# Start-up reordering of the attention/MoE kernel: earlier load of the second batch, part of the rope tables moved to ScalarE, the first norm split into more stages, router column preparation moved later

A Trainium2 kernel in Tile, reviewed for correctness before it was run.

## The reference

~~~python
import numpy as np
import jax
import jax.numpy as jnp
def _softmax(x, axis=-1):
    return jax.nn.softmax(x, axis=axis)
def _gelu(x):
    return jax.nn.gelu(x, approximate=True)
def _silu(x):
    return jax.nn.silu(x)
def _sigmoid(x):
    return jax.nn.sigmoid(x)
def _layernorm(x, axis=-1, eps=1e-05):
    m = jnp.mean(x, axis=axis, keepdims=True)
    v = jnp.var(x, axis=axis, keepdims=True)
    return (x - m) / jnp.sqrt(v + eps)
def _scatter_add(tgt, idx, src, axis=0):
    return tgt.at[idx].add(src)
def _segment_sum(src, seg, n):
    return jax.ops.segment_sum(src, seg, n)
kernel_name = 'mk_seq_preln_d1_jaxref_r8_f1b352'
def setup_inputs(seed: int=0):
    np.random.seed(seed)
    _w = jnp.asarray
    def _L0_attn_setup():
        import jax, jax.numpy as jnp
        import numpy as np
        import math
        S = 128
        EPS = 1e-05
        def _rope_seq(x):
            B, L, two, s = x.shape
            half = s // 2
            pos = jnp.arange(L, dtype=jnp.float32)[:, None]
            inv_freq = 10000.0 ** (jnp.arange(half, dtype=jnp.float32) / half)
            sinusoid = pos[..., None] * inv_freq[None, None, :]
            sin = jnp.sin(sinusoid)
            cos = jnp.cos(sinusoid)
            x1, x2 = jnp.split(x, 2, axis=-1)
            return jnp.concatenate([x1 * cos - x2 * sin, x2 * cos + x1 * sin], axis=-1)
        key = jax.random.key(seed)
        ks = jax.random.split(key, 8)
        B, L, D = (8, 128, 128)
        E = 2 * D
        x = jax.random.normal(ks[0], (B, L, D), dtype=jnp.float32)
        g = jnp.ones((1,), dtype=jnp.float32)
        uv_w = jax.random.normal(ks[1], (2 * E + S, D), dtype=jnp.float32) * 0.02
        gamma = jax.random.uniform(ks[2], (2, S), dtype=jnp.float32)
        beta = jax.random.uniform(ks[3], (2, S), dtype=jnp.float32)
        w_rel = jax.random.uniform(ks[4], (2 * L - 1,), dtype=jnp.float32)
        o_w = jax.random.normal(ks[5], (D, E), dtype=jnp.float32) * 0.02
        res_scale = jnp.ones((D,), dtype=jnp.float32)
        return {'x': x, 'g': g, 'uv_w': uv_w, 'gamma': gamma, 'beta': beta, 'w_rel': w_rel, 'o_w': o_w, 'res_scale': res_scale}
    _L0_attn_in = _L0_attn_setup()
    def _L0_ffn_setup():
        import jax, jax.numpy as jnp
        import numpy as np
        B, S, H, F, E, K = (4, 512, 128, 512, 8, 2)
        LN_EPS = 1e-05
        key = jax.random.key(seed)
        kx, kr, k1, k2 = jax.random.split(key, 4)
        x = jax.random.normal(kx, (B, S, H), dtype=jnp.float32)
        gamma = jnp.ones((H,), jnp.float32)
        beta = jnp.zeros((H,), jnp.float32)
        Wr = jax.random.normal(kr, (H, E), jnp.float32) * 0.02
        br = jnp.zeros((E,), jnp.float32)
        W1 = jax.random.normal(k1, (E, H, F), jnp.float32) * (1.0 / np.sqrt(H))
        b1 = jnp.zeros((E, F), jnp.float32)
        W2 = jax.random.normal(k2, (E, F, H), jnp.float32) * (1.0 / np.sqrt(F))
        b2 = jnp.zeros((E, H), jnp.float32)
        return {'x': x, 'gamma': gamma, 'beta': beta, 'Wr': Wr, 'br': br, 'W1': W1, 'b1': b1, 'W2': W2, 'b2': b2}
    _L0_ffn_in = _L0_ffn_setup()
    _d = {'L0_attn_x': _L0_attn_in['x'], 'L0_attn_g': _L0_attn_in['g'], 'L0_attn_uv_w': _L0_attn_in['uv_w'], 'L0_attn_gamma': _L0_attn_in['gamma'], 'L0_attn_beta': _L0_attn_in['beta'], 'L0_attn_w_rel': _L0_attn_in['w_rel'], 'L0_attn_o_w': _L0_attn_in['o_w'], 'L0_attn_res_scale': _L0_attn_in['res_scale'], 'L0_ffn_gamma': _L0_ffn_in['gamma'], 'L0_ffn_beta': _L0_ffn_in['beta'], 'L0_ffn_Wr': _L0_ffn_in['Wr'], 'L0_ffn_br': _L0_ffn_in['br'], 'L0_ffn_W1': _L0_ffn_in['W1'], 'L0_ffn_b1': _L0_ffn_in['b1'], 'L0_ffn_W2': _L0_ffn_in['W2'], 'L0_ffn_b2': _L0_ffn_in['b2']}
    _x0 = _d['L0_attn_x']
    _d['L0_attn_x'] = jax.random.normal(jax.random.fold_in(jax.random.key(seed), 1), (8, 512, 128), dtype=_x0.dtype)
    del _x0
    return _d
def reference(L0_attn_x, L0_attn_g, L0_attn_uv_w, L0_attn_gamma, L0_attn_beta, L0_attn_w_rel, L0_attn_o_w, L0_attn_res_scale, L0_ffn_gamma, L0_ffn_beta, L0_ffn_Wr, L0_ffn_br, L0_ffn_W1, L0_ffn_b1, L0_ffn_W2, L0_ffn_b2):
    def _L0_attn_ref(x, g, uv_w, gamma, beta, w_rel, o_w, res_scale):
        import jax, jax.numpy as jnp
        import numpy as np
        import math
        S = 128
        EPS = 1e-05
        def _rope_seq(x):
            B, L, two, s = x.shape
            half = s // 2
            pos = jnp.arange(L, dtype=jnp.float32)[:, None]
            inv_freq = 10000.0 ** (jnp.arange(half, dtype=jnp.float32) / half)
            sinusoid = pos[..., None] * inv_freq[None, None, :]
            sin = jnp.sin(sinusoid)
            cos = jnp.cos(sinusoid)
            x1, x2 = jnp.split(x, 2, axis=-1)
            return jnp.concatenate([x1 * cos - x2 * sin, x2 * cos + x1 * sin], axis=-1)
        B, L, D = x.shape
        E = (uv_w.shape[0] - S) // 2
        sqrt_s = math.sqrt(S)
        norm = jnp.linalg.norm(x, axis=-1, keepdims=True) * D ** (-0.5)
        xn = x / jnp.maximum(norm, EPS) * g
        uv = jax.nn.silu(xn @ uv_w.T)
        u = uv[..., :E]
        v = uv[..., E:2 * E]
        base = uv[..., 2 * E:]
        base = base[:, :, None, :] * gamma[None, None] + beta
        base = _rope_seq(base)
        q = base[:, :, 0]
        k = base[:, :, 1]
        qk = jnp.einsum('bis,bjs->bij', q, k)
        idx = jnp.arange(L)[None, :] - jnp.arange(L)[:, None] + (L - 1)
        qk = qk + w_rel[idx][None]
        kernel = jnp.square(jax.nn.relu(qk / sqrt_s))
        out = u * jnp.einsum('bij,bje->bie', kernel, v)
        out = out @ o_w.T
        return x * res_scale + out
    def _L0_ffn_ref(x, gamma, beta, Wr, br, W1, b1, W2, b2):
        import jax, jax.numpy as jnp
        import numpy as np
        B, S, H, F, E, K = (4, 512, 128, 512, 8, 2)
        LN_EPS = 1e-05
        residual = x
        mu = jnp.mean(x, axis=-1, keepdims=True)
        var = jnp.var(x, axis=-1, keepdims=True)
        xn = (x - mu) * jax.lax.rsqrt(var + LN_EPS) * gamma + beta
        probs = jax.nn.softmax(xn @ Wr + br, axis=-1)
        scores, idx = jax.lax.top_k(probs, K)
        def expert_fn(w):
            W1_e, b1_e, W2_e, b2_e = w
            return jax.nn.relu(xn @ W1_e + b1_e) @ W2_e + b2_e
        full = jax.lax.map(expert_fn, (W1, b1, W2, b2))
        full = jnp.moveaxis(full, 0, 2)
        c = jnp.einsum('ef,efh->eh', jax.nn.relu(b1), W2) + b2
        c_total = c.sum(axis=0)
        sel_full = jnp.take_along_axis(full, idx[..., None], axis=2)
        c_sel = c[idx]
        output = jnp.sum(scores[..., None] * (sel_full - c_sel + c_total), axis=2)
        return residual + output
    x = L0_attn_x
    x = x + _L0_attn_ref(_layernorm(x, axis=-1), L0_attn_g, L0_attn_uv_w, L0_attn_gamma, L0_attn_beta, L0_attn_w_rel, L0_attn_o_w, L0_attn_res_scale)
    x = x + _L0_ffn_ref(_layernorm(x, axis=-1), L0_ffn_gamma, L0_ffn_beta, L0_ffn_Wr, L0_ffn_br, L0_ffn_W1, L0_ffn_b1, L0_ffn_W2, L0_ffn_b2)
    return x
_drawn_inputs = setup_inputs
def setup_inputs(seed=0):
    import zlib
    import numpy as np
    out = dict(_drawn_inputs(seed))
    spreads = {'L0_attn_res_scale': (1.0, 0.2),
     'L0_ffn_gamma': (1.0, 0.2),
     'L0_ffn_beta': (0.0, 0.1),
     'L0_ffn_br': (0.0, 0.1),
     'L0_ffn_b1': (0.0, 0.1),
     'L0_ffn_b2': (0.0, 0.1)}
    factors = {}
    for name, (base, spread) in spreads.items():
        noise = np.random.default_rng([zlib.crc32(name.encode()), seed]).standard_normal(out[name].shape)
        drawn = base * np.exp(spread * noise) if base else spread * noise
        out[name] = jnp.asarray(drawn.astype(out[name].dtype))
    for name, factor in factors.items():
        out[name] = (out[name] * factor).astype(out[name].dtype)
    return out
~~~

## The kernel before

This version passed the check below.

Parts that the change does not touch are left out, as marked.

~~~python
import math
from contextlib import ExitStack
from functools import partial
import numpy as np
import concourse.bass as bass
import concourse.tile as tile
from concourse import mybir
from concourse._compat import with_exitstack
from concourse.masks import make_identity
F32 = mybir.dt.float32
BF16 = mybir.dt.bfloat16
I32 = mybir.dt.int32
AF = mybir.ActivationFunctionType
ALU = mybir.AluOpType
AX = mybir.AxisListType
PSUM = bass.MemoryType.PSUM
ENG = mybir.EngineType
P = 128
T = 256
PLANS = (2, 6)
def _blocks(B, L):
    return 2 ** int(math.log2(B * L // T) + 1)
def _slots(B, L, NE):
    whole = 2 * B * L // T - _planned(PLANS[1] - 1, L, NE)
    order = []
    for i in range(whole):
        order.append((2, i))
        if i < NE - 1:
            order.append((1, i))
    return order
def _planned(b, L, NE):
# ... lines 32 to 73 left out
):
    nc = tc.nc
    B, L, D = x.shape
    E = owT.shape[0]
    NE = wr.shape[1]
    F = (we.shape[2] * P) // (2 * P + 1)
    NFC = F // P
    NT = L // P
    NEC = E // P
    BW = 2 * L - P
    EPS = 1e-5
    N = B * L
    J = T // P
    BLOCKS = _blocks(B, L)
    SH = int(math.log2(T))
    PAY = D + 1
    DR = D + NE
    const = ctx.enter_context(tc.tile_pool(name="const", bufs=1))
    io = ctx.enter_context(tc.tile_pool(name="io", bufs=3))
    work = ctx.enter_context(tc.tile_pool(name="work", bufs=2))
    small = ctx.enter_context(tc.tile_pool(name="small", bufs=3))
    dram = ctx.enter_context(
        tc.tile_pool(name="dram", bufs=1, space=bass.MemoryType.DRAM)
    )
    ps = ctx.enter_context(tc.tile_pool(name="ps", bufs=4, space=PSUM))
    ps_h = ctx.enter_context(tc.tile_pool(name="ps_h", bufs=2, space=PSUM))
    ps_f = ctx.enter_context(tc.tile_pool(name="ps_f", bufs=2, space=PSUM))
    runs = [[], [(None, None)]]
    def pool(ins, group=None):
        if group is None or group != runs[1][-1][0]:
            runs[0], runs[1] = runs[1], []
        for _, other in runs[0]:
            if other is None:
                continue
            tc.add_manual_dep(
                ins.ins,
                other.name,
                mybir.DependencyInfo(
                    mybir.DependencyClass.NoSync, mybir.DependencyReason.DATA
                ),
                reason="order",
            )
        runs[1].append((group, ins.ins))
        return ins
    def ordered(ins, after):
        for other in after:
            tc.add_manual_dep(
                ins,
                other.name,
                mybir.DependencyInfo(
                    mybir.DependencyClass.Sync, mybir.DependencyReason.DATA
                ),
                reason="all of the rows",
            )
    side = []
    def drip(n):
        while n > 0 and side:
            if next(side[0], side) is side:
                side.pop(0)
            else:
                n -= 1
    def drip_all():
        drip(1 << 30)
    waiting = {"rows": [], "ys": []}
    def scatter(group):
        i = waiting[group].pop(0)()
        return i
    def pace(ins):
        for group in ("rows", "ys"):
            if waiting[group]:
                ordered(scatter(group), [ins.ins])
                return
    def scatter_all(group, leave=0):
        while len(waiting[group]) > leave:
            scatter(group)
    grouped = {"rows": [], "ys": []}
    def apart(ins, group, after=(), beside=()):
        if grouped[group]:
            tc.declare_no_dep(
                ins, group=group, keep=[*after, *beside], reason="other rows"
            )
        tc.add_to_no_dep_group(group, ins)
        grouped[group].append(ins)
        ordered(ins, after)
    x1_all = const.tile([P, B * NT, DR], F32, name="x1_all")
    def load_x(b):
        t = x1_all[:, b * NT : (b + 1) * NT, :D]
        nc.sync.dma_start(t, x[b].rearrange("(c p) d -> p c d", p=P))
        return t
    nc.scalar.preload_act_table(AF.Silu)
    xs = [load_x(0)]
    BASE = 2 * E + 2 * NE
    uv_sb = const.tile([D, BASE + P], F32, name="uv_sb")
    nc.sync.dma_start(uv_sb[:, BASE:], uvT[:, 2 * E :])
    cos_sb = work.tile([P, L], F32, tag="sc", name="cos_sb")
    nc.sync.dma_start(cos_sb, cosT)
    sin_sb = work.tile([P, L], F32, tag="sc", name="sin_sb")
    nc.sync.dma_start(sin_sb, sinT)
    gb_sb = const.tile([P, 8], F32, name="gb_sb")
    nc.scalar.dma_start(gb_sb, gbcols)
    g_sb = const.tile([P, 1], F32, name="g_sb")
    nc.scalar.dma_start(g_sb, g.to_broadcast([P, 1]))
    wr_sb = const.tile([D, NE], F32, name="wr_sb")
    nc.scalar.dma_start(wr_sb, wr)
    fgb_sb = const.tile([P, 3], F32, name="fgb_sb")
    nc.scalar.dma_start(fgb_sb, fgb)
    xs.append(load_x(1))
    nc.sync.dma_start(uv_sb[:, : 2 * E], uvT[:, : 2 * E])
    bias_sb = const.tile([P, BW], F32, name="bias_sb")
    nc.sync.dma_start(bias_sb, rel)
    rs_sb = const.tile([P, D], F32, name="rs_sb")
    nc.sync.dma_start(rs_sb, res_scale.to_broadcast([P, D]))
    for b in range(2, B):
        xs.append(load_x(b))
    rb1 = const.tile([P, NE, NFC], F32, name="rb1")
    nc.sync.dma_start(rb1, b1T)
    ow_sb = const.tile([P, NEC, DR], F32, name="ow_sb")
    nc.sync.dma_start(ow_sb[:, :, :D], owT.rearrange("(c p) d -> p c d", p=P))
    own_sb = work.tile([P, E], F32, tag="xl", name="own_sb")
    nc.sync.dma_start(own_sb, ow)
    br_sb = const.tile([P, NE], F32, name="br_sb")
    nc.sync.dma_start(br_sb, br.to_broadcast([P, NE]))
    cst_sb = const.tile([P, cst.shape[1]], F32, name="cst_sb")
    nc.sync.dma_start(cst_sb, cst)
    ids_sb = const.tile([P, N // P, 2], I32, name="ids_sb")
    nc.sync.dma_start(ids_sb, ids)
    b2_sb = const.tile([NE, D], F32, name="b2_sb")
    nc.sync.dma_start(b2_sb, b2)
    def cc(name):
        at, n = consts[name]
        return cst_sb[:, at : at + n]
    ident = const.tile([P, P], F32, name="ident")
    make_identity(nc, ident)
    ones = const.tile([P, P], F32, name="ones")
    nc.vector.memset(ones, 1.0)
    ones_bf = const.tile([P, P], BF16, name="ones_bf")
    nc.vector.memset(ones_bf, 1.0)
    seen0 = const.tile([P, NE], BF16, name="seen0")
    nc.vector.memset(seen0, 0.0)
    mhalf = const.tile([P, 2 * B * NT], F32, name="mhalf")
    nc.vector.memset(mhalf, -0.5)
    WE_BUFS = 7
    no_rows = const.tile([P, NT, PAY], F32, name="no_rows")
    pool(nc.gpsimd.memset(no_rows, 0.0))
    pool(nc.gpsimd.memset(no_rows[:, :, D:].bitcast(I32), 2 * N))
    rows = dram.tile([T + NE * BLOCKS * T, PAY], F32, name="rows")
    by_expert = rows[T:, :].rearrange("(e r) d -> e r d", e=NE)
    ys = dram.tile([2 * N, D], F32, name="ys")
    lg_all = const.tile([P, B * NT, NE], F32, name="lg_all")
    mv_all = const.tile([P, B * NT, 2], F32, name="mv_all")
    top_all = const.tile([P, 2, B * NT], F32, name="top_all")
    gc = const.tile([P, 2, L], F32, name="gc")
    gs = const.tile([P, 2, L], F32, name="gs")
    gb = const.tile([P, 2, L], F32, name="gb")
    def swapped_tables():
        for j in range(2):
            pool(
                nc.gpsimd.tensor_scalar(
                    gs[:, j], sin_sb, gb_sb[:, 2 + j : 3 + j], None, ALU.mult
                )
            )
    def rope_tables():
        for j in range(2):
            nc.vector.tensor_scalar(
                gc[:, j], cos_sb, gb_sb[:, j : j + 1], None, ALU.mult
            )
        for j in range(2):
            nc.vector.tensor_scalar(
                gb[:, j], cos_sb, gb_sb[:, 4 + j : 5 + j], None, ALU.mult
            )
            nc.vector.scalar_tensor_tensor(
                gb[:, j], sin_sb, gb_sb[:, 6 + j : 7 + j], gb[:, j], ALU.mult, ALU.add
            )
    def moments(mv, src, name):
        st = small.tile([P, NT, 6], F32, tag="st", name=f"st_{name}")
        for c in range(NT):
            ins = nc.vector.bn_stats(st[:, c, :], src[:, c, :])
            if c % 2:
                pace(ins)
            drip(1)
        for c in range(NT):
            nc.vector.bn_aggr(mv[:, c, :], st[:, c, :])
    norms = {}
    mv_a = const.tile([P, B * NT, 2], F32, name="mv_a")
    def attention_norms(batches):
        at, n = batches[0] * NT, len(batches) * NT
        mean, var = mv_a[:, at : at + n, 0], mv_a[:, at : at + n, 1]
        name = f"n{batches[0]}"
        sc = const.tile([P, 2, n], F32, name=f"sc_{name}")
        nc.vector.tensor_scalar(sc[:, 1], var, EPS**3, None, ALU.max)
        nc.vector.tensor_scalar(sc[:, 0], var, EPS, None, ALU.add)
        flat = sc.rearrange("p k n -> p (k n)")
        pool(nc.gpsimd.tensor_tensor(flat, flat, mhalf[:, : 2 * n], ALU.pow))
        yield
        of = const.tile([P, 2, n], F32, name=f"of_{name}")
        for k in (1, 0):
            nc.vector.scalar_tensor_tensor(
                of[:, k], mean, -1.0, sc[:, k], ALU.mult, ALU.mult
            )
        back = const.tile([P, 2, n], F32, name=f"back_{name}")
        nc.vector.reciprocal(back[:, 0], sc[:, 1])
        nc.vector.tensor_tensor(back[:, 1], back[:, 0], sc[:, 0], ALU.mult)
        for i, b in enumerate(batches):
            norms[b] = [t[:, :, i * NT : (i + 1) * NT] for t in (sc, of, back)]
        yield
    def first_norm():
        mean, var = mv_a[:, :NT, 0], mv_a[:, :NT, 1]
        sc = const.tile([P, 2, NT], F32, name="sc_first")
        nc.vector.tensor_scalar(sc[:, 1], var, EPS**3, None, ALU.max)
        pool(nc.gpsimd.tensor_tensor(sc[:, 1], sc[:, 1], mhalf[:, :NT], ALU.pow))
        nc.vector.tensor_scalar(sc[:, 0], var, EPS, None, ALU.add)
        pool(nc.gpsimd.tensor_tensor(sc[:, 0], sc[:, 0], mhalf[:, :NT], ALU.pow))
        router_scaled()
        xn = work.tile([P, NT, D], F32, tag="xn", name="xn_first")
        for c in range(NT):
            nc.vector.tensor_scalar(
                xn[:, c],
                xs[0][:, c],
                mean[:, c : c + 1],
                sc[:, 1, c : c + 1],
                ALU.subtract,
                ALU.mult,
            )
        A[0]["xn"] = xn
        of = const.tile([P, 2, NT], F32, name="of_first")
        back = const.tile([P, 2, NT], F32, name="back_first")
        yield
        nc.vector.scalar_tensor_tensor(
            of[:, 0], mean, -1.0, sc[:, 0], ALU.mult, ALU.mult
        )
        nc.vector.reciprocal(back[:, 0], sc[:, 1])
        nc.vector.tensor_tensor(back[:, 1], back[:, 0], sc[:, 0], ALU.mult)
        norms[0] = (sc, of, back)
        yield
    def scaled(dst, src, scale, offset):
        for c in range(NT):
            nc.scalar.activation(
                dst[:, c],
                src(c),
                AF.Identity,
                bias=offset[:, c : c + 1],
                scale=scale[:, c : c + 1],
            )
    w = small.tile([P, NE], F32, tag="rest", name="router")
    mean_of = work.tile([P, P], F32, tag="ua", name="mean_of")
    nc.vector.memset(mean_of, 1.0 / D)
    def router_scaled():
        nc.vector.tensor_scalar(w, wr_sb, fgb_sb[:, 0:1], None, ALU.mult)
        nc.vector.tensor_scalar(beta, ones, fgb_sb[:, 1:2], None, ALU.mult)
    def router_columns():
        pm = ps_f.tile([P, NE], F32, tag="pf", name="pmean")
        nc.tensor.matmul(pm, mean_of, w, start=True, stop=True)
        W = uv_sb[:, 2 * E : 2 * E + NE]
        nc.vector.tensor_tensor(W, w, pm, ALU.subtract)
        nc.vector.tensor_scalar(
            uv_sb[:, 2 * E + NE : BASE], W, fgb_sb[:, 2:3], None, ALU.mult
        )
    beta = work.tile([P, P], F32, tag="pay", name="beta", bufs=3)
    def router_out():
        pw = ps_f.tile([P, NEC + 1, NE], F32, tag="pf", name="prouter")
        W = uv_sb[:, 2 * E : 2 * E + NE]
        for c in range(NEC):
            nc.tensor.matmul(
                pw[:, c], own_sb[:, c * P : (c + 1) * P], W, start=True, stop=True
            )
        nc.tensor.matmul(pw[:, NEC], beta, wr_sb, start=True, stop=True)
        nc.vector.tensor_copy(ow_sb[:, :, D:], pw[:, :NEC])
        nc.vector.tensor_tensor(br_sb, br_sb, pw[:, NEC], ALU.add)
    A = [dict() for _ in range(B)]
    def normed(b):
        sc, of, _ = norms[b]
        xn = work.tile([P, NT, D], F32, tag="xn", name=f"xn_{b}")
        scaled(xn, lambda c: xs[b][:, c, :], sc[:, 1], of[:, 1])
        A[b]["xn"] = xn
    def lined(b):
        sc, of, _ = norms[b]
        xl = work.tile([P, NT, D], F32, tag="xl", name=f"xl_{b}")
        scaled(xl, lambda c: xs[b][:, c, :], sc[:, 0], of[:, 0])
        A[b]["xl"] = xl
    def over_experts(t):
        return t.unsqueeze(2).to_broadcast([P, NT, NE])
    def over_tokens(t):
        return t.unsqueeze(1).to_broadcast([P, NT, NE])
    def residual(b):
        lx, back = A[b]["lx"], norms[b][2]
        t = lx.rearrange("p n (k e) -> p n k e", k=2)
        pool(
            nc.gpsimd.tensor_tensor(
                t,
                t,
                back.rearrange("p k n -> p n k")
                .unsqueeze(3)
                .to_broadcast([P, NT, 2, NE]),
                ALU.mult,
            )
        )
        e = work.tile([P, NT, DR], F32, tag="xr", name=f"xr_{b}")
        pool(
            nc.gpsimd.tensor_tensor(
                e[:, :, D:], lx[:, :, :NE], lx[:, :, NE:], ALU.add
            )
        )
        xr = e[:, :, :D]
        pool(
            nc.gpsimd.tensor_tensor(
                xr,
                A[b]["xl"],
                rs_sb.unsqueeze(1).to_broadcast([P, NT, D]),
                ALU.mult,
            )
        )
        pool(nc.gpsimd.tensor_tensor(xr, xr, xs[b], ALU.add))
        A[b]["xr"] = e
    def transposed(src, name, home=ps, tag="ps"):
        pt = home.tile([P, L], F32, tag=tag, name=f"pt_{name}")
        for c in range(NT):
            nc.tensor.transpose(pt[:, c * P : (c + 1) * P], src(c), ident)
        return pt
    def turned(b):
        pt = transposed(lambda c: A[b]["xn"][:, c, :], f"a{b}")
        xnT = work.tile([P, L], F32, tag="xnT", name=f"xnT_{b}")
        nc.scalar.copy(xnT, pt)
        A[b]["xnT"] = xnT
    def projected(b, col, name, home=ps, tag="ps"):
        pp = home.tile([P, L], F32, tag=tag, name=name)
# ... lines 399 to 402 left out
    def base(b):
        pb = projected(b, BASE, f"pb_{b}", ps_f, "pf")
        bT = work.tile([P, L], F32, tag="bT", name=f"bT_{b}")
        nc.scalar.activation(bT, pb, AF.Silu, scale=g_sb)
        bsT = work.tile([P, L], F32, tag="bsT", name=f"bsT_{b}")
        h = P // 2
        nc.scalar.activation(bsT[:h], pb[h:], AF.Silu, scale=g_sb[h:])
        nc.scalar.activation(bsT[h:], pb[:h], AF.Silu, scale=g_sb[:h])
        A[b].update(bT=bT, bsT=bsT)
    def values(b):
        v = work.tile([P, NT, E], F32, tag="v", name=f"v_{b}")
        lx = small.tile([P, NT, 2 * NE], F32, tag="lx", name=f"lx_{b}", bufs=2)
        for c in range(NT):
            pv = ps.tile([P, E + 2 * NE], F32, tag="ps", name=f"pv_{b}_{c}")
# ... lines 417 to 422 left out
            )
            nc.scalar.activation(v[:, c, :], pv[:, :E], AF.Silu, scale=g_sb)
            nc.scalar.copy(lx[:, c, :], pv[:, E:])
        A[b]["lx"] = lx
        A[b]["v"] = v
    def gates(b):
        u = work.tile([P, NEC, L], F32, tag="u", name=f"u_{b}")
        for c in range(NEC):
            pu = projected(b, c * P, f"pu_{b}_{c}")
            nc.scalar.activation(u[:, c, :], pu, AF.Silu, scale=g_sb)
        A[b]["u"] = u
    def roped(b, mid=None):
        def both(t):
            return t.unsqueeze(1).to_broadcast([P, 2, L])
        t = work.tile([P, 2, L], F32, tag="rope_t", name=f"rope_t_{b}", bufs=1)
        r = work.tile([P, 2, L], F32, tag="rope", name=f"rope_{b}")
        for o, x0, x1, op in (
            (r, both(A[b]["bT"]), gc, ALU.mult),
            (t, both(A[b]["bsT"]), gs, ALU.mult),
            (r, r, t, ALU.add),
            (r, r, gb, ALU.add),
        ):
            ins = nc.vector.tensor_tensor(o, x0, x1, op)
# ... lines 446 to 451 left out
    def scores(b):
        q, k = A[b]["q"], A[b]["k"]
        kern = work.tile([P, NT, L], F32, tag="kern", name=f"kern_{b}")
        for jt in range(NT):
            psc = ps.tile([P, L], F32, tag="ps", name=f"psc_{b}_{jt}")
# ... lines 457 to 459 left out
            t = work.tile([P, L], F32, tag="sc", name=f"sc_{b}_{jt}")
# ... lines 461 to 474 left out
    def mixed(b, c):
        v, kern = A[b]["v"], A[b]["kern"]
        if c == 0:
            A[b]["ua"] = work.tile([P, NEC, L], F32, tag="ua", name=f"ua_{b}")
        home, tag = ((ps, "ps"), (ps_h, "ph"))[c if b < 6 else 0]
        pav = home.tile([P, L], F32, tag=tag, name=f"pav_{b}_{c}")
# ... lines 481 to 499 left out
    def merged(b):
        x1 = x1_all[:, b * NT : (b + 1) * NT, :]
        for h, (home, tag) in enumerate(((ps_h, "ph"), (ps_f, "pf"))):
            po = home.tile([P, NT // 2, DR], F32, tag=tag, name=f"pout_{b}_{h}")
# ... lines 504 to 519 left out
    s_all = const.tile([P, B, 2, NT], F32, name="s_all")
    o_all = const.tile([P, B, 2, NT], F32, name="o_all")
    def route_moments(b):
# ... lines 523 to 529 left out
        flat = s.rearrange("p k n -> p (k n)")
        pool(nc.gpsimd.tensor_tensor(flat, flat, mhalf[:, : 2 * NT], ALU.pow))
        A[b].update(s=s, o=o, mean=mv[:, :, 0])
    def payload_scales(b):
# ... lines 534 to 537 left out
    def payload(b):
        rows_written(b - 2)
        s, o = A[b]["s"][:, 0], A[b]["o"][:, 0]
        pay = work.tile([P, NT, 2, PAY], F32, tag="pay", name=f"pay_{b}", bufs=3)
# ... lines 542 to 552 left out
    def choose(b):
# ... lines 554 to 559 left out
        one = small.tile([P, 2, NT, NE], F32, tag="one", name=f"one_{b}")
        def first_max(t, k):
# ... lines 562 to 569 left out
            at = small.tile([P, NT], F32, tag=f"top{k}", name=f"top{k}_{b}")
# ... lines 571 to 575 left out
        rest = small.tile([P, NT, NE], F32, tag="rest", name=f"rest_{b}")
# ... lines 577 to 579 left out
        mask = small.tile([P, NT, NE], BF16, tag="mask", name=f"mask_{b}")
# ... lines 581 to 583 left out
    def ranked(b):
# ... lines 585 to 588 left out
        pr = ps_f.tile([P, NT, NE], F32, tag="pf", name=f"pr_{b}")
# ... lines 590 to 598 left out
    def placed(b):
        place = small.tile([P, NT, NE], F32, tag="place", name=f"place_{b}")
# ... lines 601 to 605 left out
        at = small.tile([P, 2 * NT], I32, tag="at", name=f"at_{b}")
# ... lines 607 to 611 left out
    def count(b):
        n = small.tile([P, NE], F32, tag="n", name=f"n_{b}")
# ... lines 614 to 616 left out
        s = small.tile([P, NE], BF16, tag="seen", name=f"seen_{b}", bufs=4)
        nc.vector.tensor_tensor(s, n, A[b]["seen"], ALU.add)
        seen.append(s)
    row_writes = []
    def rows_written(b):
# ... lines 622 to 625 left out
    def dispatch(b):
        at, pay = A[b]["at"], A[b]["pay"]
        def one(c, k):
            i = pool(
                nc.gpsimd.indirect_dma_start(
                    out=rows[:, :],
                    out_offset=bass.IndirectOffsetOnAxis(
# ... lines 633 to 639 left out
            apart(i, "rows", fills[: b + 2])
            row_writes.append(i)
            return i
        scatter_all("rows")
        for c in range(NT):
            for k in range(2):
                waiting["rows"].append(partial(one, c, k))
    ext = const.tile([P, 4, NE], F32, name="ext")
    nc.vector.memset(ext[:, 0], 0.0)
    old = const.tile([P, 2, NE], F32, name="old")
    def counted(b):
        pn = ps_f.tile([P, NE], F32, tag="pf", name=f"pn_{b}")
        nc.tensor.matmul(pn, ones_bf, seen[b + 1], start=True, stop=True)
        n = small.tile([P, NE], F32, tag="pn", name=f"count_{b}")
        nc.vector.tensor_copy(n, pn)
        A[b]["pn"] = n
    def blocks(b, dst, more):
        ni = small.tile([P, NE], I32, tag="ni", name=f"n_int_{b}_{more}")
# ... lines 658 to 673 left out
    def table(name, n, at, end, halves):
        first = small.tile([P, n], F32, tag="first", name=f"first_{name}")
        nc.vector.tensor_tensor(first, end, halves[0], ALU.subtract)
        yield
        what = small.tile([P, n], F32, tag="what", name=f"what_{name}")
        nc.vector.tensor_tensor(what, halves[1], first, ALU.subtract)
        yield
        mine = small.tile([P, n], F32, tag="mine", name=f"mine_{name}")
# ... lines 682 to 687 left out
        where = const.tile([P, 1], I32, name=f"where_{name}")
# ... lines 689 to 692 left out
    def summed(name, n, halves):
        end = small.tile([P, n], F32, tag="end", name=f"end_{name}")
# ... lines 695 to 699 left out
    def plan(b, K):
# ... lines 701 to 704 left out
        halves = small.tile([P, n, NE], F32, tag="halves", name=f"halves_{b}")
        nc.vector.tensor_tensor(halves, ext[:, 1 : n + 1], ext[:, :n], ALU.subtract)
        yield
        at = small.tile([P, n, NE], F32, tag="from", name=f"from_{b}")
# ... lines 709 to 727 left out
    def last_plan(z):
        n = 5 * NE
        halves = const.tile([P, 5, NE], F32, name="halves_last")
        at = const.tile([P, 5, NE], F32, name="from_last")
        ni = small.tile([P, NE], I32, tag="ni", name="n_int_last")
# ... lines 733 to 736 left out
        single = small.tile([P, NE], F32, tag="single", name="single")
# ... lines 738 to 767 left out
        t = small.tile([P, 3], F32, tag="slot", name="slot_last")
# ... lines 769 to 791 left out
    def fill(lo, hi):
        new = []
        if lo == 0:
            new.append(
                nc.sync.dma_start(
                    rows[:T, :].rearrange("(p j) d -> p j d", j=J), no_rows[:, :J, :]
                ).ins
            )
        for b in range(lo, hi):
# ... lines 801 to 807 left out
            ).ins
            new.append(i)
        for i in new:
            tc.add_to_no_dep_group("rows", i)
            grouped["rows"].append(i)
            fills.append(i)
    acc = const.tile([P, 2, D], F32, name="c_parts")
    c_total = const.tile([P, D], F32, name="c_total")
    W = {}
    def own_load(e):
        w = work.tile([P, 2, F], F32, tag="rope", name=f"wo_{e}")
# ... lines 819 to 830 left out
    def own_terms():
        pt = ps_f.tile([P, D], F32, tag="pf", name="pc_total")
# ... lines 833 to 844 left out
    S = {}
    writes = []
    def step_loads(s, plan_of, i, size, b):
# ... lines 848 to 852 left out
        w = io.tile([P, we.shape[2]], F32, tag="we", name=f"we_{s}", bufs=WE_BUFS)
        nc.sync.dma_start(w, we[bass.ds(e, 1)].rearrange("o p f -> (o p) f"))
        xs_t = io.tile([P, J, PAY], F32, tag="xs", name=f"xs_{s}", bufs=8)[:, :size]
# ... lines 856 to 859 left out
        apart(load.ins, "rows", fills + row_writes)
        S[s] = dict(xs=xs_t, w=w, size=size)
    def step_turned(s):
        n = S[s]["size"]
        px = ps_f.tile([P, n * P], F32, tag="pf", name=f"px_{s}")
        for j in range(n):
            nc.tensor.transpose(
                px[:, j * P : (j + 1) * P], S[s]["xs"][:, j, :D], ident
            )
        tag = f"xT{n}"
# ... lines 870 to 872 left out
        xT = work.tile([P, n * P], F32, tag=tag, name=f"xT_{s}")
        ins = nc.scalar.activation(
            xT, px, AF.Identity, bias=fgb_neg[:, 1:2], scale=fgb_neg[:, 0:1]
        )
        if state["free"]:
            pace(ins)
        at = small.tile([P, J], I32, tag="own", name=f"own_{s}", bufs=10)
        nc.scalar.copy(at[:, :n], S[s]["xs"][:, :, D].bitcast(I32))
        S[s]["at"] = at
        b1 = S[s]["w"][:, 2 * F :]
        m = small.tile([P, 2, NFC], F32, tag="m", name=f"m_{s}", bufs=4)
        nc.scalar.activation(m[:, 0], b1, AF.Relu, scale=-1.0)
        nc.scalar.activation(m[:, 1], b1, AF.Relu)
        S[s].update(xT=xT, m=m)
    def step_hidden(s, parts=1):
# ... lines 888 to 892 left out
        h = work.tile([P, NFC, n], F32, tag=tag, name=f"h_{s}")
        size = n // parts
        for k in range(parts):
            at = slice(k * size, (k + 1) * size)
            for i in range(NFC // 2):
                home, tag = (ps, "ps") if state["free"] else (ps_h, "ph")
                ph = home.tile([P, 2, size], F32, tag=tag, name=f"ph_{s}_{k}_{i}")
# ... lines 900 to 920 left out
    def step_out(s, parts=1):
        w, h, n = S[s]["w"], S[s]["h"], S[s]["size"]
        scatter_all("ys", 12 if s < n_first else 6)
        y = io.tile([P, n, D], F32, tag=f"y{n}", name=f"y_{s}", bufs=7 if n > 1 else 4)
        size = n // parts
        for k in range(parts):
            home, tag = (ps_h, "ph") if state["free"] else (ps_f, "pf")
            py = home.tile([P, size, D], F32, tag=tag, name=f"py_{s}_{k}")
# ... lines 929 to 939 left out
            if state["free"]:
                ins = nc.scalar.activation(part, py, AF.Copy, scale=-1.0)
            else:
                ins = nc.vector.tensor_scalar(part, py, -1.0, None, ALU.mult)
# ... lines 944 to 948 left out
    def step_sent(s, blocks):
        y, at = S[s]["y"], S[s]["at"]
        def one(j):
            i = pool(
                nc.gpsimd.indirect_dma_start(
                    out=ys[:, :],
                    out_offset=bass.IndirectOffsetOnAxis(
# ... lines 956 to 964 left out
            apart(i, "ys")
            writes.append(i)
            return i
        for j in blocks:
            waiting["ys"].append(partial(one, j))
    def written(s):
        n = sum(todo[i][2] for i in range(s))
# ... lines 972 to 974 left out
    sc_all = const.tile([P, 2, B * NT], F32, name="scores")
    s_sum = const.tile([P, B * NT], F32, name="scores_sum")
    def softmax():
        n = B * NT
        p = const.tile([P, n, NE], F32, name="probs")
# ... lines 980 to 1009 left out
    def combined(b, after):
        tag = ("v", "u", "ua", "pay")[b % 4]
        y = work.tile(
# ... lines 1013 to 1015 left out
        apart(i, "ys", after, reads)
        reads.append(i)
        A[b]["Y"] = y
    def finished(b):
        y, x1 = A[b]["Y"], A[b]["x1"]
        for c in range(NT):
            at = b * NT + c
            nc.scalar.activation(
                y[:, c, 1, :], y[:, c, 1, :], AF.Copy, scale=sc_all[:, 1, at : at + 1]
            )
            nc.vector.scalar_tensor_tensor(
                x1[:, c, :],
                y[:, c, 0, :],
                sc_all[:, 0, at : at + 1],
                x1[:, c, :],
                ALU.mult,
                ALU.add,
            )
        nc.vector.tensor_tensor(x1, x1, y[:, :, 1, :], ALU.add)
    def stored(b):
        nc.sync.dma_start(out[b].rearrange("(c p) d -> p c d", p=P), A[b]["x1"])
    state = dict(s=0, out=0, loaded=0, turned=0, rate=1, free=False, x=0, h=0)
    todo = []
    def more_steps(which, sizes, b):
        for i, size in enumerate(sizes):
            todo.append((which, i, size, b))
    AHEAD = 4
    WARM = 3
    def load_steps(upto):
        while state["loaded"] < min(upto, len(todo)):
            s = state["loaded"]
            step_loads(s, *todo[s])
            state["loaded"] += 1
    def turn_step(s):
        if s == state["turned"] and s < len(todo):
            step_turned(s)
            state["turned"] += 1
    def unit(mid=None, rate=1):
        s = state["s"]
        deep = 2 if state["free"] else 1
        state["rate"] = rate
        load_steps(s + 1 + AHEAD)
        if s < len(todo):
            turn_step(s)
            for _ in step_hidden(s):
                pass
        for ahead in range(1, deep + 1):
            turn_step(s + ahead)
        if mid:
            mid()
        while state["out"] <= s - deep:
            for _ in step_out(state["out"]):
                pass
            state["out"] += 1
        state["s"] += 1
    def last_unit():
        s = NSTEPS - 1
        for _ in step_out(s - 2):
            pass
        for _ in zip(step_hidden(s, 2), step_out(s - 1, 2)):
            pass
        for _ in step_out(s, 2):
            scatter_all("ys")
    plans = {
        b: _planned(b, L, NE) - (_planned(b - 1, L, NE) if b > PLANS[0] else 0)
        for b in range(*PLANS)
    }
    slots = _slots(B, L, NE)
    n_first = sum(plans.values())
    NSTEPS = n_first + len(slots)
    def held(blocks):
        return n_first + blocks + NE - 1
    old_done = {3: held(NE + 1), 4: held(5 * 2 * L // T + NE - n_first)}
    with tc.manual_schedule(engines={ENG.PE, ENG.Activation, ENG.DVE, ENG.SP}):
        tri_bf = const.tile([P, P], BF16, name="tri_bf")
        fgb_neg = const.tile([P, 3], F32, name="fgb_neg")
        def norm(b):
            moments(mv_a[:, b * NT : (b + 1) * NT, :], xs[b], f"a{b}")
        norms_of = {}
        def norms_begun(*batches):
            norms_of[batches[-1]] = attention_norms(batches)
            next(norms_of[batches[-1]])
        for i in range(WARM):
            warm = ps.tile([P, L], F32, tag="ps", name=f"warm_{i}")
            nc.tensor.matmul(
                warm,
                ones,
                ones.unsqueeze(1).to_broadcast([P, NT, P]),
                start=True,
                stop=True,
            )
        norm(0)
        norms_of[0] = first_norm()
        next(norms_of[0])
        turned(0)
        norm(1)
        base(0)
        norms_begun(1)
        swapped_tables()
        next(norms_of[0])
        rope_tables()
        next(norms_of[1])
        normed(1)
        router_columns()
        fill(0, B)
        def chosen(b):
            side.insert(0, choose(b))
        def route_end(b):
            placed(b)
            count(b)
            dispatch(b)
        def made_plan(b):
            counted(b)
            def chain():
                if b in (3, 4):
                    yield from touched(b)
                if b in plans:
                    where = yield from plan(b, plans[b])
                    more_steps(where, [2] * plans[b], b)
                if b == B - 1:
                    where = yield from last_plan(b)
                    more_steps(where, [size for size, _ in slots], b)
            side.append(chain())
        gates(0)
        turned(1)
        values(0)
        base(1)
        values(1)
        roped(0)
        nc.vector.tensor_scalar(rb1, rb1, 0.0, None, ALU.max)
        norm(2)
        norm(3)
        norms_begun(2, 3)
        lined(0)
        residual(0)
        scores(0)
        next(norms_of[3])
        normed(2)
        roped(1)
        nc.vector.tensor_copy(tri_bf, cc("tri"))
        router_out()
        nc.vector.tensor_scalar(fgb_neg, fgb_sb, -1.0, None, ALU.mult)
        for i in range(1, B):
            if 1 < i < B - 1:
                turned(i + 1)
            mixed(i - 1, 0)
            if i == 1:
                turned(2)
            gated(i - 1, 0)
            if i - 3 in plans:
                made_plan(i - 3)
            if i > 1:
                chosen(i - 2)
                drip(2)
                payload_scales(i - 2)
                drip(2)
            if i + 1 < B:
                base(i + 1)
            if i > 1:
                values(i)
                payload(i - 2)
            if i > 6:
                unit()
            mixed(i - 1, 1)
            if 1 < i < B - 1:
                roped(i + 1, partial(gated, i - 1, 1))
            else:
                gated(i - 1, 1)
            if i == 6:
                turn_step(0)
            lined(i)
            if i + 2 < B:
                if i % 2 == 0:
                    next(norms_of[i + 3])
                normed(i + 2)
            gates(i)
            if i > 5:
                unit()
            residual(i)
            merged(i - 1)
            if i > 5:
                unit(rate=2)
            scores(i)
            if i == 1:
                roped(2)
            if i > 1:
                ranked(i - 2)
            route_moments(i - 1)
            if i > 1:
                route_end(i - 2)
            for b in ((4, 5), (6,), (7,))[i - 1] if i < 4 else ():
                norm(b)
            if i in (1, 3):
                norms_begun(i + 3, i + 4)
            if i > 4:
                drip_all()
                load_steps(AHEAD)
        a, z = B - 2, B - 1
        mixed(z, 0)
        made_plan(a - 1)
        gated(z, 0)
        chosen(a)
        drip(2)
        payload_scales(a)
        drip(2)
        payload(a)
        mixed(z, 1)
        gated(z, 1)
        state["free"] = True
        def last_merged():
            merged(z)
            route_moments(z)
        def last_payload():
            ranked(a)
            route_end(a)
            payload_scales(z)
            payload(z)
            chosen(z)
        def last_routed():
# ... lines 1235 to 1253 left out
        def own():
# ... lines 1255 to 1261 left out
            for b in range(B):
                yield from own_added(b)
        side.append(own())
        while state["s"] < NSTEPS - 1:
            unit()
            s = state["s"]
            next(probs, None)
            if b < B and s > 18:
                rest_of(b)
# ... lines 1271 to 1311 left out
):
    import concourse.bacc as bacc
    from concourse.bass_utils import run_bass_kernel_spmd
    B, L, D = L0_attn_x.shape
    S = L0_attn_gamma.shape[1]
    NE, F = L0_ffn_b1.shape
# ... lines 1318 to 1351 left out
    args = [
        nc.dram_tensor(n, a.shape, mybir.dt.from_np(a.dtype), kind="ExternalInput").ap()
        for n, a in arrays.items()
    ]
    args.append(nc.dram_tensor("out_x", (B, L, D), F32, kind="ExternalOutput").ap())
# ... lines 1357 to 1361 left out
~~~

## The change

The change shortens the path from the first loads to the first projections. The second batch's load is queued earlier, and two of the rope table products go from VectorE to ScalarE. The first norm's generator yields at more points, so that the normalised rows, the transposes and `base(0)` are issued ahead of work needed later. The centring of the router weights becomes filler between the vector operations of `roped(0)`, and the residual scale factors of batch 0 are finished just before `lined(0)`.

~~~diff
--- before.py
+++ after.py
@@ -164,8 +164,9 @@
     xs = [load_x(0)]
     BASE = 2 * E + 2 * NE
     uv_sb = const.tile([D, BASE + P], F32, name="uv_sb")
     nc.sync.dma_start(uv_sb[:, BASE:], uvT[:, 2 * E :])
+    xs.append(load_x(1))
     cos_sb = work.tile([P, L], F32, tag="sc", name="cos_sb")
     nc.sync.dma_start(cos_sb, cosT)
     sin_sb = work.tile([P, L], F32, tag="sc", name="sin_sb")
     nc.sync.dma_start(sin_sb, sinT)
@@ -176,9 +177,8 @@
     wr_sb = const.tile([D, NE], F32, name="wr_sb")
     nc.scalar.dma_start(wr_sb, wr)
     fgb_sb = const.tile([P, 3], F32, name="fgb_sb")
     nc.scalar.dma_start(fgb_sb, fgb)
-    xs.append(load_x(1))
     nc.sync.dma_start(uv_sb[:, : 2 * E], uvT[:, : 2 * E])
     bias_sb = const.tile([P, BW], F32, name="bias_sb")
     nc.sync.dma_start(bias_sb, rel)
     rs_sb = const.tile([P, D], F32, name="rs_sb")
@@ -224,8 +224,13 @@
     top_all = const.tile([P, 2, B * NT], F32, name="top_all")
     gc = const.tile([P, 2, L], F32, name="gc")
     gs = const.tile([P, 2, L], F32, name="gs")
     gb = const.tile([P, 2, L], F32, name="gb")
+    def table_parts():
+        for j in range(2):
+            nc.scalar.activation(
+                gb[:, j], cos_sb, AF.Identity, scale=gb_sb[:, 4 + j : 5 + j]
+            )
     def swapped_tables():
         for j in range(2):
             pool(
                 nc.gpsimd.tensor_scalar(
@@ -237,11 +242,8 @@
             nc.vector.tensor_scalar(
                 gc[:, j], cos_sb, gb_sb[:, j : j + 1], None, ALU.mult
             )
         for j in range(2):
-            nc.vector.tensor_scalar(
-                gb[:, j], cos_sb, gb_sb[:, 4 + j : 5 + j], None, ALU.mult
-            )
             nc.vector.scalar_tensor_tensor(
                 gb[:, j], sin_sb, gb_sb[:, 6 + j : 7 + j], gb[:, j], ALU.mult, ALU.add
             )
     def moments(mv, src, name):
@@ -281,10 +283,9 @@
         sc = const.tile([P, 2, NT], F32, name="sc_first")
         nc.vector.tensor_scalar(sc[:, 1], var, EPS**3, None, ALU.max)
         pool(nc.gpsimd.tensor_tensor(sc[:, 1], sc[:, 1], mhalf[:, :NT], ALU.pow))
         nc.vector.tensor_scalar(sc[:, 0], var, EPS, None, ALU.add)
-        pool(nc.gpsimd.tensor_tensor(sc[:, 0], sc[:, 0], mhalf[:, :NT], ALU.pow))
-        router_scaled()
+        yield
         xn = work.tile([P, NT, D], F32, tag="xn", name="xn_first")
         for c in range(NT):
             nc.vector.tensor_scalar(
                 xn[:, c],
@@ -296,8 +297,10 @@
             )
         A[0]["xn"] = xn
         of = const.tile([P, 2, NT], F32, name="of_first")
         back = const.tile([P, 2, NT], F32, name="back_first")
+        yield
+        pool(nc.gpsimd.tensor_tensor(sc[:, 0], sc[:, 0], mhalf[:, :NT], ALU.pow))
         yield
         nc.vector.scalar_tensor_tensor(
             of[:, 0], mean, -1.0, sc[:, 0], ALU.mult, ALU.mult
         )
@@ -1106,18 +1109,20 @@
             )
         norm(0)
         norms_of[0] = first_norm()
         next(norms_of[0])
-        turned(0)
         norm(1)
-        base(0)
         norms_begun(1)
+        router_scaled()
         swapped_tables()
         next(norms_of[0])
+        table_parts()
+        turned(0)
+        next(norms_of[1])
+        next(norms_of[0])
+        normed(1)
+        base(0)
         rope_tables()
-        next(norms_of[1])
-        normed(1)
-        router_columns()
         fill(0, B)
         def chosen(b):
             side.insert(0, choose(b))
         def route_end(b):
@@ -1140,9 +1145,10 @@
         turned(1)
         values(0)
         base(1)
         values(1)
-        roped(0)
+        roped(0, router_columns)
+        next(norms_of[0])
         nc.vector.tensor_scalar(rb1, rb1, 0.0, None, ALU.max)
         norm(2)
         norm(3)
         norms_begun(2, 3)
~~~

## The check

The check is the build for the chip, then a run in the instruction-level simulator with its race detector on. The run must end, and the outputs must be finite and agree with the reference within bounds. The ways it can end:

A. it passes
B. a data race: two accesses to the same memory (SBUF, PSUM or DRAM) that nothing orders, a PSUM bank conflict among them
C. a semaphore race: a wait that different increments can meet, or an increment or clear that is not ordered with a wait and can change what the wait sees
D. deadlock or hang: instructions wait on each other for ever, whether the build finds the cycle, the simulator stops, or the run times out
E. NaN or inf turns up in an output or on the way
F. wrong values: finite, but they differ from the reference by more than the check allows
G. a read of memory that was never written or still holds another tile's data, or an access out of bounds
H. the build refuses the kernel: no space, an operand or instruction that the hardware rules do not allow, or a check of the builder such as low-precision accumulation
I. the chip stops the program with an error

## The review, before the run

**Router columns of `uv_sb` (highest risk).** `uv_sb` is `[D, BASE + P]` with `BASE = 2 * E + 2 * NE`. With E = 256 and NE = 8, BASE is 528.
- The loads write columns 528 to 655 (`uv_sb[:, BASE:]`) and 0 to 511 (`uv_sb[:, : 2 * E]`).
- Columns 512 to 527 have one writer, `router_columns()`. It writes `W` at `2 * E : 2 * E + NE`, then `uv_sb[:, 2 * E + NE : BASE]`.

Their readers outside `router_columns()` itself are `values(b)` and `router_out()`. In `values`, `pv` is `[P, E + 2 * NE]`, or 272 columns. The matmul call itself is elided, but `nc.scalar.copy(lx[:, c, :], pv[:, E:])` takes the last 16 columns as router products. `residual` scales them and adds the two halves into `e[:, :, D:]`. The moving operand must therefore cover columns 256 to 527 of `uv_sb`.

Before the change, `router_columns()` came ahead of `fill(0, B)`, `gates(0)` and `values(0)`. Now the order is `gates(0)`, `turned(1)`, `values(0)`, `base(1)`, `values(1)`, `roped(0, router_columns)`. Wherever the elided part of `roped` calls `mid`, that is after both `values` calls.

PE is under `manual_schedule`, so its order is the written one. NT = 4, so eight matmuls read columns 512 to 527 before anything writes them. Tile derives dependencies from that same order. It gives the later VectorE write a wait on these reads, and it cannot give the reads a wait on the write. The order is enforced, so this is not a race. The bytes are simply unwritten, and the simulator holds NaN there.

Each output column depends on its own moving column, so `v` stays good. All 16 columns of `lx` are bad for batches 0 and 1. They would go on to the logits, the expert choice and the scatter offsets. Batches 2 to 7 call `values` after the write and are sound.

**First norm generator.** It now has four yields and four `next` calls.
- `A[0]["xn"]` is set by the second call, before `turned(0)`.
- The second `pow` on `sc[:, 0]` is issued by the third call, after the VectorE add.
- `norms[0]` is set by the fourth call, before `lined(0)` and `residual(0)`. Safe.

**`norms_of[1]`.** The second `next` precedes `normed(1)`. Safe.

**`gb`.** ScalarE writes it in `table_parts()`, and VectorE updates it in place in `rope_tables()`. Both touch one tracked tile in the right order. Per the ScalarE page of the Trainium skill, the affine step is fp32, so an Identity with a scale column is numerically sound. Safe.

**`cos_sb` and `sin_sb`.** They hold the two "sc" slots until the table work ends. `scores(0)` takes those slots later. Safe.

**`mean_of`, `w`, `beta`.** They share "ua", "rest" and "pay". They are written before use, and each tag's next tenant comes after `roped(0)`. Safe.

**PSUM.** `ps_f` has two slots. `pb_0` and `pb_1` come first, and `pmean` waits for ScalarE to finish reading `pb_0`. ScalarE does not depend on `pmean` for that, so there is no cycle. VectorE's write of `W` waits for the PE reads of `values(1)`, which already precede `pmean`. Safe.

**Loads.** `xs` is still appended in batch order, and the DMA destinations are disjoint. Safe.

**Pool order.** Program order is kept through `pool(...)`: first `pow`, batch 1 `pow`, `gs`, then the second `pow`. Safe.

The place deserving least trust is `values(0)` and `values(1)` standing ahead of `roped(0, router_columns)`. The remaining doubt is naming: the cause is a read of never-written SBUF, and the stop may be reported as a NaN in `pv` or `lx`.

Chances: A 3%, B 1%, C 1%, D 2%, E 38%, F 2%, G 51%, H 1%, I 1%.

Forecast: G.

## The result

The version read memory that it had not written, or went out of bounds.

~~~text
RuntimeError: Attempt to read data for sbuf tensor uv_sb_81 (id: 7) accessed memory that's partially uninitialized
~~~

## The repair

A later version passed the same check. Against the failing version:

~~~diff
--- before.py
+++ after.py
@@ -1111,18 +1111,19 @@
         norms_of[0] = first_norm()
         next(norms_of[0])
         norm(1)
         norms_begun(1)
         router_scaled()
         swapped_tables()
         next(norms_of[0])
         table_parts()
         turned(0)
+        router_columns()
         next(norms_of[1])
         next(norms_of[0])
         normed(1)
         base(0)
         rope_tables()
         fill(0, B)
         def chosen(b):
             side.insert(0, choose(b))
         def route_end(b):
@@ -1140,19 +1141,19 @@
                 if b == B - 1:
                     where = yield from last_plan(b)
                     more_steps(where, [size for size, _ in slots], b)
             side.append(chain())
         gates(0)
         turned(1)
         values(0)
         base(1)
         values(1)
-        roped(0, router_columns)
+        roped(0)
         next(norms_of[0])
         nc.vector.tensor_scalar(rb1, rb1, 0.0, None, ALU.max)
         norm(2)
         norm(3)
         norms_begun(2, 3)
         lined(0)
         residual(0)
         scores(0)
         next(norms_of[3])
~~~

## Which parts matter

Each of these was run through the same check:

- only the part of the repair at lines 1120 to 1120 (from `next(norms_of[1])`) of the failing version: passed the check
- only the part of the repair at lines 1149 to 1149 (from `roped(0, router_columns)`) of the failing version: read memory that it had not written, or went out of bounds, as before

## Why

**The fault.** `uv_sb` is `[D, BASE + P]` with `BASE = 2 * E + 2 * NE`. `uv_w` has 2·256 + 128 rows, so E is 256. NE is 8, so BASE is 528 and the tile has 656 columns.

Two loads write to it. `nc.sync.dma_start(uv_sb[:, BASE:], uvT[:, 2 * E :])` fills columns 528 to 655. `nc.sync.dma_start(uv_sb[:, : 2 * E], uvT[:, : 2 * E])` fills 0 to 511. Columns 512 to 527 have one writer in the printed code, `router_columns()`. It forms the centred router weights in `W = uv_sb[:, 2 * E : 2 * E + NE]` and their scaled copy up to `BASE`.

`values(b)` depends on those sixteen columns. Its PSUM tile is `[P, E + 2 * NE]`, 272 columns wide, and `nc.scalar.copy(lx[:, c, :], pv[:, E:])` takes the last 16 as router products. The matmul itself is among the lines left out, but 272 columns that end in the router part are columns 256 to 527 of `uv_sb`.

**The order.** Before the change, `router_columns()` stood after `normed(1)` and ahead of `fill(0, B)`, so it also came before `gates(0)` and `values(0)`. The change removed that call and passed the function to `roped(0, router_columns)`. The written order became `gates(0)`, `turned(1)`, `values(0)`, `base(1)`, `values(1)`, `roped(0, router_columns)`.

PE and VectorE are both named in `tc.manual_schedule(...)`, so their instructions keep that order. The dependencies follow it as well: the VectorE writes come later in the code, so Tile makes them wait for the reads. It gives the reads no wait on them.

The matmuls of `values(0)` therefore read 256 loaded columns and 16 unwritten ones. This matches the tool's wording, which names `uv_sb_81` and says "partially uninitialized". The earlier PE readers take loaded ranges only: `base(0)` projects from `BASE`, and `gates(0)` from `c * P`.

**The repair.** One line matters: `router_columns()` placed after `turned(0)`. Its inputs are ready there. `router_scaled()` has already written `w`, and `mean_of` is set by a memset at the top. The write now precedes every reader of columns 512 to 527, so Tile orders the reads after it. This is a cure: the intended weights are in place when they are read.

The other edit, `roped(0, router_columns)` to `roped(0)`, does not remove the fault. With the first part alone the kernel passed. In that variant `router_columns()` is called a second time and recomputes the same values from `w` and `mean_of`, so the edit only removes repeated work. With the second part alone the kernel failed as before. No call to `router_columns()` is then left in the printed code.

The other changes are still present in the repaired version, which passed. They include the earlier `load_x(1)`, the ScalarE products in `table_parts()`, and the extra yields of `first_norm()`.

**What is not settled.** The message names a tensor, not an instruction or a column range. That the reader is the matmul of `values(0)` rests on the order of the code and the tile widths.

## On a chip

Yes: PE would multiply by whatever bytes lay in columns 512 to 527, so the router products of batches 0 and 1 would be wrong unless those bytes happened to be the router weights, and nothing in the printed code checks for it. This rests on the order of the code; no chip run is shown, and what those bytes would hold is not known.

## The review in hindsight

The forecast was right in letter and in cause. The deciding step was to split `uv_sb` into written ranges and find that "Columns 512 to 527 have one writer, `router_columns()`". The review then compared the new place of that call with both `values` calls. It recovered the left-out matmul's operand from the `[P, E + 2 * NE]` tile and the `pv[:, E:]` copy.

It also separated an unwritten read from a race: the later write can be made to wait on the reads, never the reverse. That closed B for the right reason.

Its remaining doubt was whether the stop would be reported as a NaN, with 38% on E. The simulator refused the read of `uv_sb` itself. Among the places it called safe, the staged first norm, the `gb` update and the load order remain in the repaired version, which passed.

## What to carry to other kernels

When a call that produces data is moved later, as filler or as a callback, list the exact column ranges it writes and find the first reader of each. Loads that fill the rest of a tile do not cover a gap that only the moved call fills. Automatic dependencies follow the order of the code, so a write placed after its reader is made to wait for that reader and cannot feed it. Where the matmul is out of sight, the width of its PSUM tile and the slices taken from it help to infer which operand columns it needs.
